# A change to a kernel

A Trainium2 kernel in raw Bass for eight cores. Each change is traced through the code before it is run; then its result is given, and at the end why.

## The inputs

From the reference program:

~~~python
kernel_name = 'mk_prb_d1_jaxref_1024_a71427'
def setup_inputs(seed: int = 0):
    np.random.seed(seed)
    _w = jnp.asarray
    def _L0_attn_setup():
        import jax, jax.numpy as jnp
        import numpy as np
        H = 1024
        NH = 16
        HD = H // NH
        key = jax.random.key(seed)
        ks = jax.random.split(key, 9)
        s = 0.02
        return {'hidden_states': jax.random.normal(ks[0], (2, 2048, H), dtype=jnp.float32), 'Wq': jax.random.normal(ks[1], (H, H), dtype=jnp.float32) * s, 'bq': jnp.zeros((H,), dtype=jnp.float32), 'Wk': jax.random.normal(ks[2], (H, H), dtype=jnp.float32) * s, 'bk': jnp.zeros((H,), dtype=jnp.float32), 'Wv': jax.random.normal(ks[3], (H, H), dtype=jnp.float32) * s, 'bv': jnp.zeros((H,), dtype=jnp.float32), 'Wo': jax.random.normal(ks[4], (H, H), dtype=jnp.float32) * s, 'bo': jnp.zeros((H,), dtype=jnp.float32)}
    _L0_attn_in = _L0_attn_setup()
    def _L0_ffn_setup():
        import jax, jax.numpy as jnp
        import numpy as np
        B, N, D = (4, 2048, 1024)
        SPARSITY = 0.01
        key = jax.random.key(seed)
        k1, k2, k3 = jax.random.split(key, 3)
        x = jax.random.normal(k1, (B, N, D), dtype=jnp.float32)
        spatial = jax.random.normal(k2, (D, D), dtype=jnp.float32) * 0.02
        freq = jnp.fft.fft(spatial, axis=-1)
        k = int(D * SPARSITY)
        mag = jnp.abs(freq)
        kth = jax.lax.top_k(mag, k)[0][:, -1:]
        w_sparse = jnp.where(mag >= kth, freq, 0.0 + 0j)
        bias = jax.random.normal(k3, (D,), dtype=jnp.float32) * 0.01
        return {'x': x, 'w_freq_real': jnp.real(w_sparse).astype(jnp.float32), 'w_freq_imag': jnp.imag(w_sparse).astype(jnp.float32), 'bias': bias}
    _L0_ffn_in = _L0_ffn_setup()
    _d = {
        "L0_attn_hidden_states": _L0_attn_in["hidden_states"],
        "L0_attn_Wq": _L0_attn_in["Wq"],
        "L0_attn_bq": _L0_attn_in["bq"],
        "L0_attn_Wk": _L0_attn_in["Wk"],
        "L0_attn_bk": _L0_attn_in["bk"],
        "L0_attn_Wv": _L0_attn_in["Wv"],
        "L0_attn_bv": _L0_attn_in["bv"],
        "L0_attn_Wo": _L0_attn_in["Wo"],
        "L0_attn_bo": _L0_attn_in["bo"],
        "L0_ffn_w_freq_real": _L0_ffn_in["w_freq_real"],
        "L0_ffn_w_freq_imag": _L0_ffn_in["w_freq_imag"],
        "L0_ffn_bias": _L0_ffn_in["bias"],
    }
    _x0 = _d["L0_attn_hidden_states"]
    _d["L0_attn_hidden_states"] = jax.random.normal(jax.random.fold_in(jax.random.key(seed), 1), (8, 4096, 1024), dtype=_x0.dtype)
    del _x0
    return _d
~~~

## The kernel

This version passes the check below.

~~~python
import contextlib
import numpy as np
import concourse.bass as bass
import concourse.mybir as mybir
from concourse.bass_utils import run_bass_kernel_spmd
F32 = mybir.dt.float32
F16 = mybir.dt.float16
AF = mybir.ActivationFunctionType
ALU = mybir.AluOpType
T = 4096
D = 1024
NPAIR = 8
NG = 64
NST = 16
NSTEP = NG * NST
NTT = T // 128
NP = 5
LN64 = float(np.log(64.0))
SLOTS_A_STEP = 2.65
CREDIT_MAX = 3.5
CHORE_A_STEP = 0.6
NXH = 7
AHEAD = 5
FIRST_F = 20
EARLY_Q = (56, 57, 58, 59)
def pair_of(g):
    return g // 8
def d1_kinds(cp):
    return [("D1", cp + 2 * c, a) for a in range(8) for c in range(2)]
def d2_kinds(r):
    return [("D2", r, b, pp) for b in range(2) for pp in range(2)]
class Plan:
    def __init__(self):
        self.jobs = []
        self.head = []
        self.slots = []
        self.done = []
        self.chores = []
        self.chore_ord = {}
        self.z_at = {}
        self.tail = []
        self.fil_ord = {}
        self.con_ord = {}
        self.where = {}
        self.bank = {}
        self.before = {}
        self.last_bank = 1
        self.holder = [None, None]
        self._build()
    @staticmethod
    def n_slots(kind):
        return {"V": 16, "F": 9, "D1": 4, "D2": 8, "O1": 6, "O2": 2}.get(kind[0], 8)
    @staticmethod
    def cost(kind):
        return 0.5 if kind[0] in ("V", "D2") else 1.0
    def _begin(self, kind):
        self.jobs.append(kind)
        j = len(self.jobs) - 1
        self.where[kind] = j
        self.bank[j] = 1 - self.last_bank
        if kind[0] != "Z":
            self.last_bank = self.bank[j]
        self.before[j] = self.holder[self.bank[j]]
        self.holder[self.bank[j]] = j
        return j
    def _end(self, j):
        if self.jobs[j][0] != "Z":
            self.fil_ord[j] = len(self.fil_ord)
        self.con_ord[j] = len(self.con_ord)
    def _build(self):
        for b in range(8):
            here = []
            for kind in ([("K", 0, b)] + ([("Q", b)] if b < 2 else [])
                         + [("V", 0, 2 * b), ("V", 0, 2 * b + 1)]):
                j = self._begin(kind)
                self._end(j)
                here.append(j)
            self.head.append(here)
        todo = []
        dft = []
        for cp in range(2):
            todo += [("U", cp, a, i) for a in range(8) for i in range(6 if cp else 4)]
            dft += d1_kinds(cp)
            for c in range(2):
                todo += [("W", cp + 2 * c, i) for i in range(10)]
                dft += d2_kinds(cp + 2 * c)
        back = dft + [("V", 1, b) for b in range(16)]
        back += [("F", r) for r in range(FIRST_F)]
        back += [("V", 2, b) for b in range(16)]
        back += [("F", r) for r in range(FIRST_F, 64)]
        back += [("V", 3, b) for b in range(16)]
        first = []
        ended_at, chore_at = {}, {}
        now, at, credit, time = None, 0, 0.0, 0.0
        def job_ready(kind, s):
            if kind[0] == "D1":
                cp = kind[1] % 2
                return chore_at.get(("U", cp, kind[2], 5 if cp else 3), s) < s - 2
            if kind[0] == "D2":
                return chore_at.get(("W", kind[1], 9), s) < s - 3
            if kind[0] == "Q" and kind[1] in EARLY_Q:
                return ended_at.get(("V", 3, 15), s) < s
            return True
        def chore_ready(c, s):
            if c[0] == "U":
                if c[2] >= 2:
                    need = [("D1", c[1], c[2] - 2), ("D1", c[1] + 2, c[2] - 2)]
                else:
                    need = d1_kinds(0)[-4:] if c[1] else []
                n = 8 * c[1] + c[2]
                if n >= 9 and ended_at.get(("D2", 2, 1, 1), s) > s - 4:
                    return False
                if n >= 2 and chore_at.get(("U", *divmod(n - 2, 8), 1), s) > s - 4:
                    return False
            else:
                need = d1_kinds(c[1] % 2)
                if c[1] >= 2:
                    need = need + d2_kinds(c[1] - 2)
                elif c[1] == 1:
                    need = need + d2_kinds(2)
            return all(ended_at.get(k, s) < s for k in need)
        for s in range(NSTEP):
            g, d = divmod(s, NST)
            p, qs = divmod(g, 8)
            if d == 0:
                if g == 48:
                    first += [("K", 7, 0), ("K", 7, 1)] + [("Q", i) for i in EARLY_Q]
                    back += [("O1", i) for i in range(64)]
                if g + 2 < NG and g + 2 not in EARLY_Q:
                    first.append(("Q", g + 2))
                if p < 6 or (p == 6 and qs >= 2):
                    first.append(("K", p + 1, qs))
            if p == 7 and qs >= 1 and d == 4:
                back = [("O2", 8 * (qs - 1) + i) for i in range(8)] + back
            if s >= NST - 1:
                credit = min(credit + SLOTS_A_STEP, CREDIT_MAX)
                time = min(time + CHORE_A_STEP, 1.5)
            mine = []
            while todo and chore_ready(todo[0], s) and time > 0.0:
                c = todo.pop(0)
                time -= 0.7 if c[0] == "W" and c[2] < 6 else 0.42
                chore_at[c] = s
                self.chore_ord[c] = len(self.chore_ord)
                mine.append(c)
            self.chores.append(mine)
            here, ended = [], []
            while now is not None or first or back:
                if now is None:
                    pick = next((q for q in (first, back) if q and job_ready(q[0], s)), None)
                    if pick is None:
                        break
                    now, at = self._begin(pick.pop(0)), 0
                kind = self.jobs[now]
                if credit < self.cost(kind):
                    break
                credit -= self.cost(kind)
                here.append((now, at))
                at += 1
                if at == self.n_slots(kind):
                    self._end(now)
                    ended.append(now)
                    ended_at[kind] = s
                    now = None
            self.slots.append(here)
            self.done.append(ended)
            if d == 0 and g >= 1:
                self.z_at[s] = self._begin(("Z", g - 1))
                self._end(self.z_at[s])
        assert not todo
        assert now is None or self.jobs[now][0][0] == "O"
        self.open_at_end = (now, at)
        self.z_last = self._begin(("Z", NG - 1))
        self._end(self.z_last)
        if now is not None:
            self._end(now)
            self.tail.append(now)
        for kind in back + [("O2", 56 + i) for i in range(8)]:
            j = self._begin(kind)
            self._end(j)
            self.tail.append(j)
        self.ended_at = ended_at
        self.rows = [k for k in self.jobs if k[0] in ("F", "O1", "O2")]
        self.row_of = {k: n for n, k in enumerate(self.rows)}
        assert len(self.rows) == 192
        for r in range(64):
            assert self.row_of[("F", r)] + NXH <= self.row_of[("O1", r)]
            assert self.row_of[("O1", r)] + NXH <= self.row_of[("O2", r)]
        for g in range(2, NG):
            assert ended_at[("Q", g)] < NST * g - 2
        for p in range(1, 8):
            assert ended_at[("K", p, 7)] < 8 * NST * p - 2
        for v in range(1, 4):
            for i in range(16):
                assert ended_at[("V", v, i)] < 16 * NST * v + i - 2
def build_nc():
    plan = Plan()
    jobs = plan.jobs
    nc = bass.Bass("TRN2", target_bir_lowering=False, dynamic_dma_scratch_size=8192)
    x_d = nc.dram_tensor("x", [T, D], F32, kind="ExternalInput").ap()
    wq_d = nc.dram_tensor("wq", [128, 8, 1024], F32, kind="ExternalInput").ap()
    wk_d = nc.dram_tensor("wk", [128, 8, 1024], F32, kind="ExternalInput").ap()
    wv_d = nc.dram_tensor("wv", [128, 4, 2048], F32, kind="ExternalInput").ap()
    wo_d = nc.dram_tensor("wo", [128, 8, 1024], F32, kind="ExternalInput").ap()
    bqk_d = nc.dram_tensor("bqkT", [128, 16], F32, kind="ExternalInput").ap()
    bo_d = nc.dram_tensor("bo_row", [1, D], F32, kind="ExternalInput").ap()
    fb_d = nc.dram_tensor("fb_row", [1, D], F32, kind="ExternalInput").ap()
    bv_d = nc.dram_tensor("bv_row", [4, 512], F32, kind="ExternalInput").ap()
    wr_d = nc.dram_tensor("wr", [128, 8, 1024], F32, kind="ExternalInput").ap()
    wi_d = nc.dram_tensor("wi", [128, 8, 1024], F32, kind="ExternalInput").ap()
    tw_d = nc.dram_tensor("twid", [128, 6144], F16, kind="ExternalInput").ap()
    ident_d = nc.dram_tensor("ident", [128, 128], F16, kind="ExternalInput").ap()
    eb_d = nc.dram_tensor("eb", [128, 128], F16, kind="ExternalInput").ap()
    one_d = nc.dram_tensor("ones", [128, 64], F16, kind="ExternalInput").ap()
    out_d = nc.dram_tensor("out", [T, D], F32, kind="ExternalOutput").ap()
    part_d = nc.dram_tensor("part_scr", [64, 128, 512], F32, kind="Internal").ap()
    def sb(name, cols, dt=F16):
        return nc.alloc_sbuf_tensor(name, [128, cols], dt).ap()
    XNT = sb("xnt", 8 * T)
    SL = sb("slots", 9 * 4096)
    KB = sb("kbuf", 2 * 4096)
    QB = sb("qbuf", 3 * 512)
    PB = sb("pbuf", NP * 2048)
    PSB = sb("psum_p", 2 * 2048)
    WKB = sb("wkb", 2 * 1024)
    WQB = sb("wqb", 2 * 1024)
    WVB = sb("wvb", 2048)
    XH = sb("xh", NXH * 512, F32)
    RT = sb("rt", 512, F32)
    R16 = sb("r16", 16, F32)
    BVB = sb("bvb", 512)
    BZ = sb("bz", 1024)
    EB = sb("ebt", 128)
    ID = sb("identt", 128)
    ONE = sb("onest", 64)
    BQK = sb("bqkt", 16, F32)
    ST = sb("st", 2 * 12, F32)
    MV = sb("mv", 8 * 2, F32)
    LNV = sb("lnv", 8, F32)
    RSTD = sb("rstd", 8, F32)
    EPSB = sb("epsb", 1, F32)
    def slot(i):
        return SL[:, i * 4096:(i + 1) * 4096]
    def ot(p):
        return slot(8 if p == 0 else p - 1)
    def pbuf(s):
        return PB[:, (s % NP) * 2048:(s % NP + 1) * 2048]
    def psb(g):
        return PSB[:, (g % 2) * 2048:(g % 2 + 1) * 2048]
    def qbuf(g):
        if g in EARLY_Q:
            return WVB[:, (g - EARLY_Q[0]) * 512:(g - EARLY_Q[0] + 1) * 512]
        return QB[:, (g % 3) * 512:(g % 3 + 1) * 512]
    def kbuf(p):
        return KB[:, (p % 2) * 4096:(p % 2 + 1) * 4096]
    def xh(n):
        return XH[:, (n % NXH) * 512:(n % NXH + 1) * 512]
    MM = SL[:, 6 * 4096:8 * 4096]
    GB = SL[:, 2 * 4096:4 * 4096]
    TMP = SL[:, 4 * 4096:4 * 4096 + 2048]
    TW = SL[:, 4 * 4096 + 2048:6 * 4096]
    WB = [WVB, TMP]
    xh16 = XH.bitcast(F16)
    EO = [xh16[:, i * 512:(i + 1) * 512] for i in range(2)]
    UB = xh16[:, 1024:3072]
    x_a = SL[:, 2 * 4096:5 * 4096].bitcast(F32)
    XT = [x_a[:, i * 1024:(i + 1) * 1024] for i in range(6)]
    XN = [SL[:, 5 * 4096 + i * 1024:5 * 4096 + (i + 1) * 1024] for i in range(4)]
    def ub(c, a):
        return UB[:, ((a % 2) * 2 + c) * 512:((a % 2) * 2 + c + 1) * 512]
    def tw(r, cc):
        return TW[:, (2 * r + cc) * 768:(2 * r + cc + 1) * 768]
    def gq(c, q):
        return GB[:, c * 4096 + q * 1024:c * 4096 + (q + 1) * 1024]
    def vq(c, rho):
        return {0: gq(c, 0), 1: TMP[:, 0:1024], 2: gq(c, 1), 3: TMP[:, 1024:2048]}[rho]
    def part(ap, m):
        return ap.rearrange("p (c m k) -> p m c k", c=2, m=2)[:, m]
    ps = [nc.alloc_psum_tensor(f"pS{i}", [128, 1024], F32).ap() for i in range(2)]
    po = [nc.alloc_psum_tensor(f"pO{i}", [128, 512], F32).ap() for i in range(2)]
    pf = [nc.alloc_psum_tensor(f"pF{i}", [128, 512], F32).ap() for i in range(2)]
    ptr = po[1].bitcast(F16)
    with contextlib.ExitStack() as stack:
        def sem(name):
            return stack.enter_context(nc.semaphore(name))
        s_con = sem("consts_in")
        s_tw = sem("twiddles_in")
        s_x = [sem(f"x_in{i}") for i in range(6)]
        s_w = [sem(f"wf_in{i}") for i in range(2)]
        s_wk = [sem(f"wk_in{i}") for i in range(2)]
        s_wq = [sem(f"wq_in{i}") for i in range(2)]
        s_wv = sem("wv_in")
        s_wo = sem("wo_in")
        s_hl = [sem(f"half_in{i}") for i in range(NXH)]
        s_hs = [sem(f"half_out{i}") for i in range(NXH)]
        s_ms = sem("memsets")
        s_st = sem("stats")
        s_rs = sem("rstd")
        s_xn = sem("xn")
        s_tp = sem("transposed")
        s_xt = sem("xnt")
        s_dft = sem("dft_sums")
        s_id = sem("identity_in")
        s_bz = sem("bias_rows_in")
        s_sc = sem("scores")
        s_ex = sem("exps")
        s_pv = sem("pv")
        s_add = sem("adds")
        s_z = sem("sums")
        s_nrm = sem("norm")
        s_fil = sem("filler")
        s_con2 = sem("consumed")
        blk = stack.enter_context(nc.Block())
        def adds_at(s):
            g, d = divmod(s, NST)
            return g * (NST - 1) + max(d, 1)
        @blk.tensor
        def _(te):
            def transposes(t):
                te.wait_ge(s_xn, t + 1)
                if t >= 1:
                    te.wait_ge(s_xt, t)
                for j in range(8):
                    at = 512 * (j % 2) + j // 2
                    last = te.transpose(ptr[:, j * 128:(j + 1) * 128],
                                        XN[t % 4][:, at:at + 509:4], ID)
                last.then_inc(s_tp, 1)
            def filler(j, i):
                kind = jobs[j]
                b = pf[plan.bank[j]]
                if i == 0 and plan.before[j] is not None:
                    te.wait_ge(s_con2, plan.con_ord[plan.before[j]] + 1)
                end = i == plan.n_slots(kind) - 1
                if kind[0] == "K":
                    p, tb = kind[1:]
                    if i == 0 and tb == 0:
                        te.wait_ge(s_wk[p % 2], (p // 2 + 1) * 16)
                    w = WKB[:, (p % 2) * 1024 + i * 128:(p % 2) * 1024 + (i + 1) * 128]
                    mm = te.matmul(b, w, XNT[:, i * T + tb * 512:i * T + (tb + 1) * 512],
                                   start=(i == 0), stop=end)
                elif kind[0] == "Q":
                    p, tb = divmod(kind[1], 8)
                    if i == 0 and tb == 0:
                        te.wait_ge(s_wq[p % 2], (p // 2 + 1) * 16)
                    w = WQB[:, (p % 2) * 1024 + i * 128:(p % 2) * 1024 + (i + 1) * 128]
                    mm = te.matmul(b, w, XNT[:, i * T + tb * 512:i * T + (tb + 1) * 512],
                                   start=(i == 0), stop=end)
                elif kind[0] == "V":
                    v, tt = kind[1:]
                    if i == 0 and tt == 0:
                        te.wait_ge(s_wv, (v + 1) * 48)
                    t, k = 2 * tt + i // 8, i % 8
                    mm = te.matmul(b[:, (i // 8) * 256:(i // 8 + 1) * 256],
                                   XNT[:, k * T + t * 128:k * T + (t + 1) * 128],
                                   WVB[:, k * 256:(k + 1) * 256],
                                   start=(k == 0), stop=(k == 7), skip_group_check=True)
                elif kind[0] == "F":
                    t, h = divmod(kind[1], 2)
                    if i == 0 and kind[1] == 0:
                        te.wait_ge(s_con2, plan.con_ord[plan.where[("D2", 3, 1, 1)]] + 1)
                    if i < 8:
                        mm = te.matmul(b, XNT[:, i * T + t * 128:i * T + (t + 1) * 128],
                                       MM[:, i * 1024 + h * 512:i * 1024 + (h + 1) * 512],
                                       start=(i == 0), stop=False)
                    else:
                        mm = te.matmul(b, EB, BZ[:, h * 512:(h + 1) * 512], start=False, stop=True)
                elif kind[0] == "D1":
                    r, a = kind[1:]
                    m, cc = divmod(i, 2)
                    if i == 0:
                        te.wait_ge(s_tw, 16)
                        te.wait_ge(s_dft, plan.chore_ord[("U", r % 2, a, 5 if r % 2 else 3)] + 1)
                    u = ub(r // 2, a)
                    mm = te.matmul(b, u[:, (2 * m + cc) * 128:(2 * m + cc + 1) * 128],
                                   tw(r, cc)[:, m * 256:m * 256 + 512], start=(i == 0), stop=end)
                elif kind[0] == "D2":
                    r, nb, pp = kind[1:]
                    h, i2 = divmod(i, 4)
                    m, cc = divmod(i2, 2)
                    if i == 0:
                        te.wait_ge(s_dft, plan.chore_ord[("W", r, 9)] + 1)
                    v = vq(r // 2, 2 * pp + h)
                    col = cc * 512 + m * 256 + nb * 128
                    mm = te.matmul(b[:, h * 256:(h + 1) * 256], v[:, col:col + 128],
                                   tw(2 * pp + h, cc)[:, m * 256:(m + 1) * 256],
                                   start=(i2 == 0), stop=(i2 == 3), skip_group_check=True)
                else:
                    t, h = divmod(kind[1], 2)
                    first, count = (0, 6) if kind[0] == "O1" else (6, 2)
                    if i == 0:
                        te.wait_ge(s_wo, 16)
                        te.wait_ge(s_nrm, 3 * 48 if kind[0] == "O1" else 3 * (57 + t // 4))
                    c = first + i
                    mm = te.matmul(b, ot(c)[:, t * 128:(t + 1) * 128],
                                   XNT[:, c * T + h * 512:c * T + (h + 1) * 512],
                                   start=(i == 0), stop=end)
                if end:
                    mm.then_inc(s_fil, 1)
            def scores(u):
                g, kc = divmod(u, 32)
                p = pair_of(g)
                if kc == 0:
                    te.wait_ge(s_con2, plan.con_ord[plan.where[("Q", g)]] + 1)
                    if g % 8 == 0 and g > 0:
                        te.wait_ge(s_con2, plan.con_ord[plan.where[("K", p, 7)]] + 1)
                if g == 0 and kc % 4 == 0:
                    te.wait_ge(s_con2, plan.con_ord[plan.where[("K", 0, kc // 4)]] + 1)
                if u >= 2:
                    te.wait_ge(s_ex, u - 1)
                k, q, b = kbuf(p), qbuf(g), ps[u % 2]
                te.matmul(b[:, 0:512], k[0:64, kc * 128:(kc + 1) * 128], q[0:64, :],
                          start=True, stop=True)
                te.matmul(b[:, 512:1024], k[64:128, kc * 128:(kc + 1) * 128], q[64:128, :],
                          start=True, stop=True, tile_position=(64, 0)).then_inc(s_sc, 1)
            def values(u):
                g, kc = divmod(u, 32)
                p = pair_of(g)
                if kc == 0:
                    if g >= 2:
                        te.wait_ge(s_nrm, 3 * (g - 1))
                    if g == 1:
                        te.wait_ge(s_xt, NTT)
                if g % 16 == 0 and kc % 2 == 0:
                    te.wait_ge(s_con2, plan.con_ord[plan.where[("V", p // 2, kc // 2)]] + 1)
                v, b = slot(p)[:, kc * 128:(kc + 1) * 128], po[g % 2]
                e = pbuf(u // 2)[:, (u % 2) * 1024:(u % 2 + 1) * 1024]
                te.matmul(b[0:64, :], v[:, 0:64], e[:, 0:512], start=(kc == 0), stop=(kc == 31),
                          skip_group_check=True)
                mm = te.matmul(b[64:128, :], v[:, 64:128], e[:, 512:1024], start=(kc == 0),
                               stop=(kc == 31), tile_position=(0, 64), skip_group_check=True)
                if u % 2 == 1:
                    mm.then_inc(s_pv, 1)
            def sums(j):
                g = jobs[j][1]
                b, e = pf[plan.bank[j]], psb(g)
                te.wait_ge(s_con2, plan.con_ord[plan.before[j]] + 1)
                te.wait_ge(s_add, adds_at(NST * g + NST - 1))
                te.matmul(b[0:64, :], ONE, e[:, 0:512], start=True, stop=False, skip_group_check=True)
                te.matmul(b[64:128, :], ONE, e[:, 512:1024], start=True, stop=False,
                          tile_position=(0, 64), skip_group_check=True)
                te.matmul(b[0:64, :], ONE, e[:, 1024:1536], start=False, stop=True,
                          skip_group_check=True)
                te.matmul(b[64:128, :], ONE, e[:, 1536:2048], start=False, stop=True,
                          tile_position=(0, 64), skip_group_check=True).then_inc(s_z, 1)
            def step(s):
                if s + 1 < NSTEP:
                    scores(2 * s + 2)
                for j, i in plan.slots[s]:
                    filler(j, i)
                if s + 1 < NSTEP:
                    scores(2 * s + 3)
                elif s >= 0:
                    te.wait_ge(s_ex, 2 * NSTEP)
                if s >= 0:
                    values(2 * s)
                    values(2 * s + 1)
                if s in plan.z_at:
                    sums(plan.z_at[s])
            te.wait_ge(s_id, 16)
            for t in range(4):
                transposes(t)
            te.wait_ge(s_con, 3 * 16)
            te.wait_ge(s_bz, 2 * 16)
            for b in range(8):
                te.wait_ge(s_xt, 4 * b + 4)
                for j in plan.head[b]:
                    for i in range(plan.n_slots(jobs[j])):
                        filler(j, i)
                if b == 0:
                    scores(0)
                    scores(1)
                else:
                    step(2 * b - 1)
                if b < 7:
                    transposes(4 * b + 4)
                step(2 * b)
                if b < 7:
                    for t in range(4 * b + 5, 4 * b + 8):
                        transposes(t)
            for s in range(15, NSTEP):
                step(s)
            now, at = plan.open_at_end
            sums(plan.z_last)
            for j in plan.tail:
                for i in range(at if j == now else 0, plan.n_slots(jobs[j])):
                    filler(j, i)
        @blk.scalar
        def _(sc):
            sc.dma_start(out=ID, in_=ident_d).then_inc(s_id, 16)
            sc.dma_start(out=EB, in_=eb_d).then_inc(s_con, 16)
            sc.dma_start(out=ONE, in_=one_d).then_inc(s_con, 16)
            sc.dma_start(out=BQK, in_=bqk_d).then_inc(s_con, 16)
            def rstd(t):
                c = t % 8
                sc.wait_ge(s_st, 3 * (t + 1))
                sc.activation(LNV[:, c:c + 1], MV[:, 2 * c + 1:2 * c + 2], AF.Ln,
                              bias=EPSB).then_inc(s_rs, 1)
                sc.wait_ge(s_rs, 2 * t + 1)
                if t >= 8:
                    sc.wait_ge(s_xn, t - 7)
                sc.activation(RSTD[:, c:c + 1], LNV[:, c:c + 1], AF.Exp,
                              scale=-0.5).then_inc(s_rs, 1)
            def exps(u):
                s = u // 2
                if u % 2 == 0 and s >= NP:
                    sc.wait_ge(s_pv, s - NP + 1)
                    sc.wait_ge(s_add, adds_at(s - NP))
                sc.wait_ge(s_sc, u + 1)
                sc.activation(pbuf(s)[:, (u % 2) * 1024:(u % 2 + 1) * 1024], ps[u % 2], AF.Exp,
                              bias=-LN64, scale=0.125).then_inc(s_ex, 1)
            sc.wait_ge(s_ms, 2)
            rstd(0)
            rstd(1)
            for t in range(NTT):
                if t + 2 < NTT:
                    rstd(t + 2)
                sc.wait_ge(s_tp, t + 1)
                sc.activation(XNT.rearrange("p (j t) -> p j t", j=8)[:, :, t * 128:(t + 1) * 128],
                              ptr.rearrange("p (j t) -> p j t", j=8),
                              AF.Copy).then_inc(s_xt, 1)
                if t % 4 == 3:
                    exps(t - 3)
                    exps(t - 2)
                elif t % 4 == 0 and t >= 4:
                    exps(t - 2)
                    exps(t - 1)
            for u in range(30, 2 * NSTEP):
                exps(u)
        @blk.vector
        def _(v):
            v.memset(BZ, 0.0).then_inc(s_ms, 1)
            v.memset(EPSB, 1e-5).then_inc(s_ms, 1)
            def stats(t):
                x, c = XT[t % 6], t % 8
                v.wait_ge(s_x[t % 6], (t // 6 + 1) * 16)
                o = ST[:, (t % 2) * 12:(t % 2 + 1) * 12]
                v.bn_stats(o[:, 0:6], x[:, 0:512]).then_inc(s_st, 1)
                v.bn_stats(o[:, 6:12], x[:, 512:1024]).then_inc(s_st, 1)
                v.wait_ge(s_st, 3 * t + 2)
                if t >= 8:
                    v.wait_ge(s_xn, t - 7)
                v.bn_aggr(MV[:, 2 * c:2 * c + 2], o).then_inc(s_st, 1)
            def consume(j):
                kind, b = jobs[j], pf[plan.bank[j]]
                v.wait_ge(s_fil, plan.fil_ord[j] + 1)
                if kind[0] == "K":
                    p, tb = kind[1:]
                    op = v.tensor_scalar(kbuf(p)[:, tb * 512:(tb + 1) * 512], b,
                                         BQK[:, 8 + p:9 + p], None, ALU.add)
                elif kind[0] == "Q":
                    p = kind[1] // 8
                    op = v.tensor_scalar(qbuf(kind[1]), b, BQK[:, p:p + 1], None, ALU.add)
                elif kind[0] == "V":
                    g2, tt = kind[1:]
                    dst = SL[:, 2 * g2 * 4096:(2 * g2 + 2) * 4096].rearrange(
                        "p (r k c) -> p k r c", r=2, k=32)[:, 2 * tt:2 * tt + 2]
                    op = v.tensor_tensor(dst, b.rearrange("p (k r c) -> p k r c", k=2, r=2),
                                         BVB.rearrange("p (k r c) -> p k r c", k=2, r=2), ALU.add)
                elif kind[0] == "D1":
                    r, a = kind[1:]
                    q, cc = divmod(a, 2)
                    op = v.tensor_copy(gq(r // 2, q)[:, cc * 512:(cc + 1) * 512], b)
                elif kind[0] == "D2":
                    r, nb, pp = kind[1:]
                    jm = 2 * r + nb
                    dst = MM[:, jm * 1024:(jm + 1) * 1024].rearrange(
                        "p (k r) -> p r k", r=4)[:, 2 * pp:2 * pp + 2]
                    op = v.tensor_scalar_mul(dst, b.rearrange("p (r k) -> p r k", r=2), 1.0 / D)
                else:
                    n = plan.row_of[kind]
                    v.wait_ge(s_hl[n % NXH], (n // NXH + 1) * 16)
                    op = v.tensor_tensor(xh(n), b, xh(n), ALU.add)
                op.then_inc(s_con2, 1)
            def chore(c):
                n = plan.chore_ord[c]
                if n >= 1:
                    v.wait_ge(s_dft, n)
                if c[0] == "U":
                    cp, a, i = c[1:]
                    n = 8 * cp + a
                    ws = WB[n % 2].rearrange("p (m q c) -> p m q c", m=2, q=4)
                    if i == 0:
                        v.wait_ge(s_w[n % 2], 32 * (n // 2 + 1))
                    if i < 2:
                        if i == 0 and (cp or a >= 2):
                            prev = ("D1", cp + 2, a - 2) if a >= 2 else ("D1", 2, 6 + a)
                            v.wait_ge(s_fil, plan.fil_ord[plan.where[prev]] + 1)
                        op = v.tensor_tensor(EO[i].rearrange("p (m c) -> p m c", m=2),
                                             ws[:, :, i], ws[:, :, i + 2],
                                             ALU.subtract if cp else ALU.add)
                    elif cp == 0:
                        op = v.tensor_tensor(ub(i - 2, a), EO[0], EO[1],
                                             ALU.subtract if i == 3 else ALU.add)
                    else:
                        k, m = divmod(i - 2, 2)
                        op = v.tensor_tensor(ub(k, a)[:, m * 256:(m + 1) * 256],
                                             EO[0][:, m * 256:(m + 1) * 256],
                                             EO[1][:, (1 - m) * 256:(2 - m) * 256],
                                             ALU.add if k == m else ALU.subtract)
                else:
                    r, i = c[1:]
                    k = r // 2
                    t0, t1 = TMP[:, 0:1024], TMP[:, 1024:2048]
                    if i == 0 and r:
                        prev = ("D2", {2: 0, 1: 2, 3: 1}[r], 1, 1)
                        v.wait_ge(s_fil, plan.fil_ord[plan.where[prev]] + 1)
                    if i == 0:
                        v.wait_ge(s_con2, plan.con_ord[plan.where[("D1", r % 2 + 2, 7)]] + 1)
                    if i < 4:
                        lo, hi = gq(k, i // 2), gq(k, i // 2 + 2)
                        op = v.tensor_tensor(hi if i % 2 else (t1 if i else t0), lo, hi,
                                             ALU.subtract if i % 2 else ALU.add)
                    elif i < 6:
                        op = v.tensor_tensor(gq(k, i - 4), t0, t1,
                                             ALU.subtract if i == 5 else ALU.add)
                    else:
                        w, m = divmod(i - 6, 2)
                        op = v.tensor_tensor(part((t1 if w else t0), m), part(gq(k, 2), m),
                                             part(gq(k, 3), 1 - m),
                                             ALU.add if w == m else ALU.subtract)
                op.then_inc(s_dft, 1)
            def norm(j):
                g = jobs[j][1]
                p, qs = divmod(g, 8)
                v.wait_ge(s_z, g + 1)
                v.transpose(RT, pf[plan.bank[j]]).then_inc(s_con2, 1)
                v.wait_ge(s_con2, plan.con_ord[j] + 1)
                v.reciprocal(R16, RT[:, 0:512:32]).then_inc(s_nrm, 1)
                v.wait_ge(s_nrm, 3 * g + 1)
                v.transpose(RT.rearrange("p (b c) -> p b c", c=32),
                            R16.unsqueeze(2).to_broadcast([128, 16, 32])).then_inc(s_nrm, 1)
                v.wait_ge(s_nrm, 3 * g + 2)
                v.wait_ge(s_pv, NST * (g + 1))
                v.tensor_tensor(ot(p)[:, qs * 512:(qs + 1) * 512], po[g % 2], RT,
                                ALU.mult).then_inc(s_nrm, 1)
            def add(s):
                g, d = divmod(s, NST)
                if d == 1:
                    v.wait_ge(s_ex, 2 * s + 2)
                    if g >= 2:
                        v.wait_ge(s_z, g - 1)
                    v.tensor_tensor(psb(g), pbuf(s - 1), pbuf(s), ALU.add).then_inc(s_add, 1)
                elif d > 1:
                    v.wait_ge(s_ex, 2 * s + 2)
                    v.wait_ge(s_add, adds_at(s) - 1)
                    v.tensor_tensor(psb(g), psb(g), pbuf(s), ALU.add).then_inc(s_add, 1)
            def normed(t):
                c = t % 8
                v.wait_ge(s_rs, 2 * t + 2)
                if t >= 4:
                    v.wait_ge(s_tp, t - 3)
                v.tensor_scalar(XN[t % 4], XT[t % 6], MV[:, 2 * c:2 * c + 1], RSTD[:, c:c + 1],
                                ALU.subtract, ALU.mult).then_inc(s_xn, 1)
            def first_jobs(b):
                if b == 0:
                    v.wait_ge(s_con, 3 * 16)
                    v.wait_ge(s_wv, 48)
                for j in plan.head[b]:
                    consume(j)
            stats(0)
            stats(1)
            for t in range(NTT):
                b, k = divmod(t, 4)
                if t + 2 < NTT:
                    stats(t + 2)
                normed(t)
                if b and k == 1:
                    first_jobs(b - 1)
                if b and k == 3:
                    add(2 * b - 2)
                if b >= 2 and k == 0:
                    add(2 * b - 3)
            first_jobs(7)
            add(13)
            add(14)
            for s in range(15, NSTEP):
                add(s)
                for j in plan.done[s]:
                    if jobs[j][0] == "V" and jobs[j][2] == 0:
                        v.wait_ge(s_wv, (jobs[j][1] + 1) * 48)
                    consume(j)
                for c in plan.chores[s]:
                    chore(c)
                if s in plan.z_at:
                    norm(plan.z_at[s])
            norm(plan.z_last)
            for j in plan.tail:
                consume(j)
        @blk.sync
        def _(sp):
            for t in range(NTT):
                if t >= 6:
                    sp.wait_ge(s_xn, t - 5)
                sp.dma_start(out=XT[t % 6], in_=x_d[t * 128:(t + 1) * 128, :]).then_inc(s_x[t % 6], 16)
            sp.wait_ge(s_tp, NTT)
            sp.dma_start(out=TW, in_=tw_d).then_inc(s_tw, 16)
            def tile(d, r):
                return d[(r // 2) * 128:(r // 2 + 1) * 128, (r % 2) * 512:(r % 2 + 1) * 512]
            def load(n):
                kind, r = plan.rows[n]
                if n >= NXH:
                    sp.wait_ge(s_hs[n % NXH], (n // NXH) * 16)
                sp.dma_start(out=xh(n), in_=tile(x_d, r) if kind == "F" else part_d[r]
                             ).then_inc(s_hl[n % NXH], 16)
            sp.wait_ge(s_fil, plan.fil_ord[plan.where[("D1", 3, 7)]] + 1)
            for n in range(AHEAD):
                load(n)
            for n in range(192):
                if n + AHEAD < 192:
                    load(n + AHEAD)
                kind, r = plan.rows[n]
                sp.wait_ge(s_con2, plan.con_ord[plan.where[(kind, r)]] + 1)
                sp.dma_start(out=tile(out_d, r) if kind == "O2" else part_d[r], in_=xh(n)
                             ).then_inc(s_hs[n % NXH], 16)
            for b in range(NXH):
                sp.wait_ge(s_hs[b], len(range(b, 192, NXH)) * 16)
        @blk.gpsimd
        def _(gp):
            def fil(kind):
                return plan.fil_ord[plan.where[kind]] + 1
            def load_wf(n):
                w = WB[n % 2]
                if n == 0:
                    gp.wait_ge(s_fil, fil(("V", 0, 15)))
                elif n == 1:
                    gp.wait_ge(s_tp, NTT)
                elif n == 9:
                    gp.wait_ge(s_fil, fil(("D2", 2, 1, 1)))
                if n >= 2:
                    cp, a = divmod(n - 2, 8)
                    gp.wait_ge(s_dft, plan.chore_ord[("U", cp, a, 1)] + 1)
                gp.dma_start(out=w[:, 0:1024], in_=wr_d[:, n % 8, :]).then_inc(s_w[n % 2], 16)
                gp.dma_start(out=w[:, 1024:2048], in_=wi_d[:, n % 8, :]).then_inc(s_w[n % 2], 16)
            def load_wk(p):
                if p >= 2:
                    gp.wait_ge(s_fil, fil(("K", p - 2, 7)))
                gp.dma_start(out=WKB[:, (p % 2) * 1024:(p % 2 + 1) * 1024],
                             in_=wk_d[:, p, :]).then_inc(s_wk[p % 2], 16)
            def load_wq(p):
                if p >= 2:
                    gp.wait_ge(s_fil, fil(("Q", 8 * (p - 2) + 7)))
                gp.dma_start(out=WQB[:, (p % 2) * 1024:(p % 2 + 1) * 1024],
                             in_=wq_d[:, p, :]).then_inc(s_wq[p % 2], 16)
            def load_wv(j):
                if j >= 1:
                    gp.wait_ge(s_fil, fil(("V", j - 1, 15)))
                    gp.wait_ge(s_con2, plan.con_ord[plan.where[("V", j - 1, 15)]] + 1)
                if j == 1:
                    gp.wait_ge(s_dft, plan.chore_ord[("U", 1, 7, 1)] + 1)
                gp.dma_start(out=WVB, in_=wv_d[:, j, :]).then_inc(s_wv, 16)
                for i in range(2):
                    gp.dma_start(out=BVB[:, i * 256:(i + 1) * 256],
                                 in_=bv_d[j:j + 1, i * 256:(i + 1) * 256].partition_broadcast(128)
                                 ).then_inc(s_wv, 16)
            load_wk(0)
            load_wq(0)
            load_wv(0)
            gp.wait_ge(s_ms, 1)
            gp.dma_start(out=BZ[0:1, :], in_=bo_d).then_inc(s_bz, 16)
            gp.dma_start(out=BZ[1:2, :], in_=fb_d).then_inc(s_bz, 16)
            load_wk(1)
            load_wq(1)
            load_wk(2)
            for n in range(16):
                load_wf(n)
            load_wv(1)
            for p in range(7):
                if 3 <= p + 2 < 8:
                    load_wk(p + 2)
                if p + 1 >= 2:
                    load_wq(p + 1)
                if p in (1, 3):
                    load_wv((p + 3) // 2)
            gp.wait_ge(s_fil, max(fil(("Q", 57)), fil(("V", 3, 15)), fil(("K", 7, 1)), fil(("F", 63))))
            gp.dma_start(out=XNT.rearrange("p (j t) -> p j t", j=8)[:, :, 0:1024],
                         in_=wo_d).then_inc(s_wo, 16)
    return nc
def _host_constants():
    m = np.arange(256, dtype=np.float64)
    tw = np.zeros((4, 2, 128, 768), np.float64)
    for r in range(4):
        for cc in range(2):
            dd = np.arange(128, dtype=np.float64) + 128 * cc
            ang = 2.0 * np.pi * np.outer(dd, 4 * m + r) / D
            tw[r, cc] = np.concatenate([np.cos(ang), np.sin(ang), -np.cos(ang)], axis=1)
    eb = np.zeros((128, 128), np.float16)
    eb[0:2, :] = 1.0
    return {"twid": np.ascontiguousarray(
                tw.astype(np.float32).astype(np.float16).transpose(2, 0, 1, 3).reshape(128, 6144)),
            "ident": np.eye(128, dtype=np.float16), "eb": eb,
            "ones": np.ones((128, 64), np.float16)}
def kernel(L0_attn_hidden_states, L0_attn_Wq, L0_attn_bq, L0_attn_Wk,
           L0_attn_bk, L0_attn_Wv, L0_attn_bv, L0_attn_Wo, L0_attn_bo,
           L0_ffn_w_freq_real, L0_ffn_w_freq_imag, L0_ffn_bias):
    f = np.float32
    x = np.ascontiguousarray(np.asarray(L0_attn_hidden_states, f))
    j, q = np.divmod(np.arange(D), 128)
    feature = 4 * ((j % 2) * 128 + q) + j // 2
    def by_column(w, n):
        return np.ascontiguousarray(
            np.asarray(w, f).T[feature].reshape(8, 128, n, D // n).transpose(1, 2, 0, 3).reshape(128, n, 8 * D // n))
    bqkT = np.ascontiguousarray(np.concatenate(
        [np.asarray(L0_attn_bq, f).reshape(8, 128).T,
         np.asarray(L0_attn_bk, f).reshape(8, 128).T], axis=1))
    bv = np.asarray(L0_attn_bv, f).reshape(4, 1, 256)
    shared = {
        "wq": by_column(L0_attn_Wq, 8), "wk": by_column(L0_attn_Wk, 8),
        "wv": by_column(L0_attn_Wv, 4),
        "wo": np.ascontiguousarray(np.asarray(L0_attn_Wo, f).T.reshape(8, 128, D).transpose(1, 0, 2)),
        "bqkT": bqkT,
        "bo_row": np.asarray(L0_attn_bo, f).reshape(1, D),
        "fb_row": np.asarray(L0_ffn_bias, f).reshape(1, D),
        "bv_row": np.ascontiguousarray(np.broadcast_to(bv, (4, 2, 256)).reshape(4, 512)),
        "wr": np.ascontiguousarray(np.asarray(L0_ffn_w_freq_real, f)
                                   .reshape(8, 128, 8, 128).transpose(1, 2, 0, 3).reshape(128, 8, 1024)),
        "wi": np.ascontiguousarray(np.asarray(L0_ffn_w_freq_imag, f)
                                   .reshape(8, 128, 8, 128).transpose(1, 2, 0, 3).reshape(128, 8, 1024)),
        **_host_constants(),
    }
    in_maps = []
    for b in range(8):
        m = dict(shared)
        m["x"] = np.ascontiguousarray(x[b])
        in_maps.append(m)
    nc = build_nc()
    res = run_bass_kernel_spmd(nc, in_maps, core_ids=list(range(8)))
    out = np.stack([res.results[b]["out"] for b in range(8)], axis=0)
    return out.astype(np.float32)
~~~

## The check

Each version is built for the chip and then run in the instruction-level simulator with its race detector on. The run must end, and the outputs must be finite and agree with the reference within bounds. A version can fail by a data race, a semaphore race, a deadlock, NaN or inf, wrong values, a read of memory that it has not written, or a refusal by the build. The simulator fills memory that was never written with NaN and refuses most reads of bytes that still belong to an earlier tile.

## Change 1, to the kernel above

~~~diff
--- before.py
+++ after.py
@@ -19,6 +19,8 @@
 SLOTS_A_STEP = 2.65
 CREDIT_MAX = 3.5
 CHORE_A_STEP = 0.6
+POOL_A_STEP = 1.9
+ON_POOL = (0, 2, 4, 6, 8, 10, 12, 14)
 NXH = 7
 AHEAD = 5
 FIRST_F = 20
@@ -37,6 +39,7 @@
         self.done = []
         self.chores = []
         self.chore_ord = {}
+        self.pool_ord = {}
         self.z_at = {}
         self.tail = []
         self.fil_ord = {}
@@ -76,10 +79,12 @@
                 self._end(j)
                 here.append(j)
             self.head.append(here)
-        todo = []
+        todo, todo_pool = [], []
         dft = []
         for cp in range(2):
-            todo += [("U", cp, a, i) for a in range(8) for i in range(6 if cp else 4)]
+            for a in range(8):
+                mine = todo_pool if 8 * cp + a in ON_POOL else todo
+                mine += [("U", cp, a, i) for i in range(6 if cp else 4)]
             dft += d1_kinds(cp)
             for c in range(2):
                 todo += [("W", cp + 2 * c, i) for i in range(10)]
@@ -91,7 +96,7 @@
         back += [("V", 3, b) for b in range(16)]
         first = []
         ended_at, chore_at = {}, {}
-        now, at, credit, time = None, 0, 0.0, 0.0
+        now, at, credit, time, pool_time = None, 0, 0.0, 0.0, 0.0
         def job_ready(kind, s):
             if kind[0] == "D1":
                 cp = kind[1] % 2
@@ -135,6 +140,12 @@
             if s >= NST - 1:
                 credit = min(credit + SLOTS_A_STEP, CREDIT_MAX)
                 time = min(time + CHORE_A_STEP, 1.5)
+                pool_time = min(pool_time + POOL_A_STEP, 2.0)
+            while todo_pool and chore_ready(todo_pool[0], s) and pool_time > 0.0:
+                c = todo_pool.pop(0)
+                pool_time -= 1.2 if c[1] and c[3] >= 2 else 2.2
+                chore_at[c] = s
+                self.pool_ord[c] = len(self.pool_ord)
             mine = []
             while todo and chore_ready(todo[0], s) and time > 0.0:
                 c = todo.pop(0)
@@ -166,7 +177,7 @@
             if d == 0 and g >= 1:
                 self.z_at[s] = self._begin(("Z", g - 1))
                 self._end(self.z_at[s])
-        assert not todo
+        assert not todo and not todo_pool
         assert now is None or self.jobs[now][0][0] == "O"
         self.open_at_end = (now, at)
         self.z_last = self._begin(("Z", NG - 1))
@@ -261,6 +272,7 @@
     WB = [WVB, TMP]
     xh16 = XH.bitcast(F16)
     EO = [xh16[:, i * 512:(i + 1) * 512] for i in range(2)]
+    EOP = [xh16[:, 3072 + i * 512:3072 + (i + 1) * 512] for i in range(2)]
     UB = xh16[:, 1024:3072]
     x_a = SL[:, 2 * 4096:5 * 4096].bitcast(F32)
     XT = [x_a[:, i * 1024:(i + 1) * 1024] for i in range(6)]
@@ -299,6 +311,7 @@
         s_tp = sem("transposed")
         s_xt = sem("xnt")
         s_dft = sem("dft_sums")
+        s_dfp = sem("dft_sums_pool")
         s_id = sem("identity_in")
         s_bz = sem("bias_rows_in")
         s_sc = sem("scores")
@@ -310,6 +323,12 @@
         s_fil = sem("filler")
         s_con2 = sem("consumed")
         blk = stack.enter_context(nc.Block())
+        def wait_first_sum(eng, cp, a, i):
+            c = ("U", cp, a, i)
+            if c in plan.pool_ord:
+                eng.wait_ge(s_dfp, plan.pool_ord[c] + 1)
+            else:
+                eng.wait_ge(s_dft, plan.chore_ord[c] + 1)
         def adds_at(s):
             g, d = divmod(s, NST)
             return g * (NST - 1) + max(d, 1)
@@ -368,7 +387,7 @@
                     m, cc = divmod(i, 2)
                     if i == 0:
                         te.wait_ge(s_tw, 16)
-                        te.wait_ge(s_dft, plan.chore_ord[("U", r % 2, a, 5 if r % 2 else 3)] + 1)
+                        wait_first_sum(te, r % 2, a, 5 if r % 2 else 3)
                     u = ub(r // 2, a)
                     mm = te.matmul(b, u[:, (2 * m + cc) * 128:(2 * m + cc + 1) * 128],
                                    tw(r, cc)[:, m * 256:m * 256 + 512], start=(i == 0), stop=end)
@@ -727,7 +746,7 @@
                     gp.wait_ge(s_fil, fil(("D2", 2, 1, 1)))
                 if n >= 2:
                     cp, a = divmod(n - 2, 8)
-                    gp.wait_ge(s_dft, plan.chore_ord[("U", cp, a, 1)] + 1)
+                    wait_first_sum(gp, cp, a, 1)
                 gp.dma_start(out=w[:, 0:1024], in_=wr_d[:, n % 8, :]).then_inc(s_w[n % 2], 16)
                 gp.dma_start(out=w[:, 1024:2048], in_=wi_d[:, n % 8, :]).then_inc(s_w[n % 2], 16)
             def load_wk(p):
@@ -745,12 +764,37 @@
                     gp.wait_ge(s_fil, fil(("V", j - 1, 15)))
                     gp.wait_ge(s_con2, plan.con_ord[plan.where[("V", j - 1, 15)]] + 1)
                 if j == 1:
-                    gp.wait_ge(s_dft, plan.chore_ord[("U", 1, 7, 1)] + 1)
+                    wait_first_sum(gp, 1, 7, 1)
                 gp.dma_start(out=WVB, in_=wv_d[:, j, :]).then_inc(s_wv, 16)
                 for i in range(2):
                     gp.dma_start(out=BVB[:, i * 256:(i + 1) * 256],
                                  in_=bv_d[j:j + 1, i * 256:(i + 1) * 256].partition_broadcast(128)
                                  ).then_inc(s_wv, 16)
+            def first_sums(cp, a, i):
+                n = plan.pool_ord[("U", cp, a, i)]
+                if n >= 1:
+                    gp.wait_ge(s_dfp, n)
+                n = 8 * cp + a
+                ws = WB[n % 2].rearrange("p (m q c) -> p m q c", m=2, q=4)
+                if i == 0:
+                    gp.wait_ge(s_w[n % 2], 32 * (n // 2 + 1))
+                if i < 2:
+                    if i == 0 and (cp or a >= 2):
+                        prev = ("D1", cp + 2, a - 2) if a >= 2 else ("D1", 2, 6 + a)
+                        gp.wait_ge(s_fil, plan.fil_ord[plan.where[prev]] + 1)
+                    op = gp.tensor_tensor(EOP[i].rearrange("p (m c) -> p m c", m=2),
+                                         ws[:, :, i], ws[:, :, i + 2],
+                                         ALU.subtract if cp else ALU.add)
+                elif cp == 0:
+                    op = gp.tensor_tensor(ub(i - 2, a), EOP[0], EOP[1],
+                                         ALU.subtract if i == 3 else ALU.add)
+                else:
+                    k, m = divmod(i - 2, 2)
+                    op = gp.tensor_tensor(ub(k, a)[:, m * 256:(m + 1) * 256],
+                                         EOP[0][:, m * 256:(m + 1) * 256],
+                                         EOP[1][:, (1 - m) * 256:(2 - m) * 256],
+                                         ALU.add if k == m else ALU.subtract)
+                op.then_inc(s_dfp, 1)
             load_wk(0)
             load_wq(0)
             load_wv(0)
@@ -760,8 +804,18 @@
             load_wk(1)
             load_wq(1)
             load_wk(2)
+            load_wf(0)
+            load_wf(1)
             for n in range(16):
-                load_wf(n)
+                cp, a = divmod(n, 8)
+                if n in ON_POOL:
+                    first_sums(cp, a, 0)
+                    first_sums(cp, a, 1)
+                if n + 2 < 16:
+                    load_wf(n + 2)
+                if n in ON_POOL:
+                    for i in range(2, 6 if cp else 4):
+                        first_sums(cp, a, i)
             load_wv(1)
             for p in range(7):
                 if 3 <= p + 2 < 8:
~~~

### Trace

**Step 1, hunks in order.**
- Constants `POOL_A_STEP`, `ON_POOL`: even n = 8·cp+a are chosen.
- `pool_ord`: a new order table.
- `todo` is split: even-n U chores go to `todo_pool`, odd-n U and all W stay in `todo`.
- `pool_time` and a second planning loop fill `chore_at` and `pool_ord`.
- The final assert covers both lists.
- `EOP`: f16 columns 3072 to 4096 of `XH`.
- `s_dfp`: a new semaphore.
- `wait_first_sum`: picks `s_dfp` or `s_dft`. It replaces the waits in D1, `load_wf` and `load_wv(1)`.
- `first_sums` on gpsimd: reads `WB`, writes `EOP` and `ub`.
- The gpsimd stream interleaves `load_wf` with `first_sums`.

**Step 2, plan tables.** `todo_pool` is filled cp 0 with a = 0, 2, 4, 6, then cp 1 with the same, i ascending. The gpsimd loop over n issues i = 0, 1, then 2 up to 4 or 6. So `pool_ord` equals program order: U(0,0,·) is 0 to 3, U(0,2,0) is 4, U(1,0,0) is 16, U(1,6,5) is 39. Apart from `chore`, which gets only Vector's own chores, every remaining index `plan.chore_ord[("U",...)]` is inside `wait_first_sum`, which tests `c in plan.pool_ord` first. No KeyError. `chore_ord` still counts only Vector chores in Vector order, so `v.wait_ge(s_dft, n)` stays exact.

**Step 3, do the plan's asserts still hold?** Vector work falls from about 57 units to 16.8 + 23.5 = 40, at 0.6 a step. Pool spends 8.8 or 9.2 per n at 1.9 a step, about 4.7 steps, beside Vector's 2.8 or 4.2 for the odd n. Earlier a pair took 5.6 or 8.4 steps in series. D1 jobs become ready no later in this estimate, so the V, Q and K deadlines should keep their slack. The exact plan was not run by hand; a small doubt stays. `chore_ready` looks up `("U", n-2, 1)`, same parity and hence same list, so neither list blocks itself.

**Step 4, EOP bytes.** `xh(n)` is 1024 f16 columns, so EO is slot 0, UB slots 1 and 2, EOP slot 3. `XH` has 7168 f16 columns, so this is in bounds. Who else touches slot 3? SP's `load(3)`, after `sp.wait_ge(s_fil, ... ("D1", 3, 7) ...)`. EOP's last reader is U(1,6,5); D1(1,6) waits `s_dfp` for it, and TensorE issues D1(3,7) later. The Trainium skill's TensorE page says matmuls start and complete in program order, so the chain from the Pool read to the SP write is closed.

**Step 5, are consecutive Pool sums ordered among themselves?** The GPSIMD page of the Trainium skill warns that consecutive Pool instructions are no barrier between the Q7 cores. `first_sums` has `if n >= 1: gp.wait_ge(s_dfp, n)`, with n the pool ordinal. U(0,0,2) waits for 2, so both EOP halves are written. U(0,2,0) waits for 4, so U(0,0,3) has finished reading EOP[0]. The last, ordinal 39, waits for 39. First reads of EOP always follow its writes.

**Step 6, UB shared by two engines.** `ub(c,a)` uses `a % 2`: Pool's even a writes columns 0 to 1023 of UB, Vector's odd a writes the rest. Overwrite: U(0,2,0) waits the filler count of D1(2,0); U(1,0,0) takes `("D1", 2, 6 + a)` = D1(2,6), the last reader of that half. D1(0,6) precedes it on TensorE. U(1,6,0) waits D1(3,4). Disjoint and ordered.

**Step 7, weight buffers.** Even n lives in WVB and is now read only by Pool; odd n lives in TMP and is read only by Vector.
- `load_wf(2)` follows `first_sums(0,0,1)` and waits `s_dfp` ≥ 2, so both reads of WVB are done.
- `load_wf(3)` waits `s_dft` for U(0,1,1).
- `load_wf(9)` waits U(0,7,1) and D2(2,1,1), the last TMP reader of the W phase.
- W(0) writes TMP after U(0,7,1), both on Vector and serialised by `s_dft`.

`s_w[n%2]` rises by 32 per load, and the next load of that parity starts only after the reader that waited for `32 * (n // 2 + 1)`. No two loads mix counts.

**Step 8, load_wv(1).** It overwrites WVB, but its wait names U(1,7,1), a Vector chore reading TMP. WVB's last readers are U(1,6,0) and U(1,6,1), on Pool, which `s_dft` does not cover. Is that a race? Before `load_wv(1)`, the same gpsimd stream runs `first_sums(1, 6, 2)`, whose `gp.wait_ge(s_dfp, n)` has n = `pool_ord[("U",1,6,2)]` = 36. Both readers (ordinals 34 and 35) have then completed, so the DMA is issued behind them.

**Step 9, deadlock through the gpsimd stream order.** `load_wf(9)` at n = 7 sits before `first_sums(1,0,·)`, while the plan may place U(1,0) before D2(2,1,1). Does D2(2,1,1) need U(1,0)? D2(2) needs W(2), which needs D1(0,·) and D1(2,·), hence cp 0 sums only. D1(1,0) comes after D2(2,1,1) in `dft`, so TensorE stalls there at most for a while.

Middle trip: first_sums(0,4) stands behind `load_wf(5)`, which waits Vector's U(0,3,1). D1(0,4) follows D1(2,3), which needs U(0,3) already, so TensorE never holds back that Vector chore.

Other direction: Vector's U(1,3,0) needs `load_wf(11)`, which is behind U(1,0,5) on Pool. U(1,3) was planned after D1(3,1), behind D1(1,0), which already needed it. U(1,1,0) needs `load_wf(9)`, whose waits the plan requires finished (`n >= 9`).

Last trip: n = 14 follows `load_wf(15)`, which waits U(1,5,1); D1(1,6) follows D1(1,5). No cycle.

**Step 10, later loads.** `load_wq(2)` for Q(16), queued at step 224, and `load_wk(3)` for step 256 now follow first_sums(1,6,5) and U(1,7,1). By step 3's rate the U chores end near step 130 to 150. V(1,0) must end before 254 and stands behind D2(3), which forces U well ahead. Q(16) therefore does not trap the stream.

**Step 11, legality.** Pool operands are f16 SBUF tiles from partition 0; `ws[:, :, i]` is [128, 2, 256] and matches EOP's view. Cross-half reads `(1 - m) * 256` stay within 512. No PSUM operand is used. The arithmetic mirrors the Vector version, so values match. The SBUF total is unchanged.

**Step 12, weighing.** No fault was found. The riskiest new access is `load_wv(1)` over WVB, whose named wait covers only the other engine; `gp.wait_ge(s_dfp, n)` inside the following sums of U(1,6) closes it. What remains is doubt about plan asserts not computed exactly. A pass is expected.

Verdict before the run: it passes the check (chance of passing: 90 in 100).

### Result

The version deadlocked.

~~~text
DeadlockException: Deadlock detected!
simulate(): machine quiescent with 5 timeline(s) still parked — deadlock:
  Core 0: PL waits for PE, PE waits for PL.
  Core 0: PL is stuck at I-27743 (EventSemaphore, just before kernel.py:828): filler (Sem146) is 284 and must be >= 287. PE I-11741 (Matmult, kernel.py:412) would add 1, but comes 29 instructions after I-11712, where PE is stuck; 147 more instructions would add to it.
  Core 0: PE is stuck at I-11712 (EventSemaphore, just before kernel.py:412): wo_in (Sem115) is 0 and must be >= 16. PL I-27744 (DMACopy, kernel.py:828) would add 16, but comes 1 instruction after I-27743, where PL is stuck.
  Core 0: SP is stuck at I-27041 (EventSemaphore, just before kernel.py:731): consumed (Sem147) is 332 and must be >= 333. DVE I-25464 (TensorTensor, kernel.py:590) would add 1, but comes 8 instructions after I-25456, where DVE is stuck; 163 more instructions would add to it.
  Core 0: ACT is stuck at I-20269 (EventSemaphore, just before kernel.py:527): scores (Sem140) is 1557 and must be >= 1558. PE I-11717 (Matmult, kernel.py:431) would add 1, but comes 5 instructions after I-11712, where PE is stuck; 490 more instructions would add to it.
  Core 0: DVE is stuck at I-25456 (EventSemaphore, just before kernel.py:664): exps (Sem141) is 1557 and must be >= 1558. ACT I-20270 (Activation, kernel.py:527) would add 1, but comes 1 instruction after I-20269, where ACT is stuck; 490 more instructions would add to it.
~~~

## Trying a fix

PE stands at wo_in in step 777 (its next score is number 1557 = 2s + 3), before an O1 job; PL issues that load only at filler 287. Before O1(0) the plan has 58 K, 50 Q, 64 V, 64 F, 32 D1 and 16 D2 jobs: 284, the filler value. Q(56) and Q(57) come next, so Q(57) is job 287 and cannot run before O1(0). The cause is `< s` for EARLY_Q: in the step in which V(3,15) ends, Q(56) is still refused, and with credit left `back` gives O1(0). The new lists under `todo_pool` changed the DFT readiness and so where in the plan V(3,15) ends. The repair must put every O1 behind Q(57); K(7,0) and K(7,1) precede it in `first`, F(63) and V(3,15) precede O1 in `back`. A gate in `job_ready` states this for any rate.

~~~diff
--- before.py
+++ after.py
@@ -106,4 +106,6 @@
             if kind[0] == "Q" and kind[1] in EARLY_Q:
                 return ended_at.get(("V", 3, 15), s) < s
+            if kind[0] == "O1":
+                return ("Q", 57) in ended_at
             return True
         def chore_ready(c, s):
~~~

In the step in which V(3,15) ends, neither head is ready, the loop breaks and the credit carries over; Q(56) and Q(57) follow, then the load of wo can pass its filler wait before PE reaches any O1. Each row r keeps its order F, O1, O2, and the pending Q(50) moves no later in estimate. Remaining risk: a deadline assert or bank order shifted by the gate, or a fault past step 777 that the deadlock hid. Both look small. Chance of passing: 90 in 100.

The patched version passed the check.

The pass bears out the order fault, on the simulator only, not on a chip. "with credit left `back` gives O1(0)" names a condition that the planner does not set: `self._begin(pick.pop(0))` runs before `if credit < self.cost(kind)`, so O1(0) begins with or without credit. The gate cures this, since one job runs at a time. It gives up an O1 start before Q(57) ends. Testing `("V", 3, 15) in ended_at` for early Q might serve too; no run tried it.

## Why change 1 failed

Whatever the TensorE queue needs from a load must not depend on a job queued behind the wait for that load. The rule comes from the code: queue order plus two semaphore waits, `te.wait_ge(s_wo, 16)` and the filler wait before the wo load. A chip would hang too.

Before the change these lines were protected only by where the plan let V(3,15) end: not in a step where Q(56) headed `first` and O1(0) headed `back`.

The trace in hindsight. Step 3 went wrong first: "D1 jobs become ready no later in this estimate, so the V, Q and K deadlines should keep their slack". The first half is false in the planner: U(0,0,3) moves from step 17 to step 18, so D1(0,0) becomes ready at step 21 instead of 20. The deadline asserts did hold, since the version was built, but the step assumed that an altered plan is safe if they hold. No assert relates O1 to Q(57) or to the wo load.

Step 9's "No cycle" covered only the weight and U-sum waits, and step 10 stopped at `load_wq` and `load_wk`. No step visited `gp.wait_ge(s_fil, max(fil(("Q", 57)), ...` against `te.wait_ge(s_wo, 16)`. Step 12's "What remains is doubt about plan asserts not computed exactly" is therefore false as well: this order was open, and no assert tests it.

The printed code shows the window: `back += [("O1", i) for i in range(64)]` at g = 48, `return True` for O1, and the strict `< s` on early Q. Whether it opens needs the deterministic credit arithmetic carried to step 777. The patched version closes it in `job_ready` and leaves the Pool sums as the change made them.

To carry over. When a change shifts a static schedule, list every wait in the emitted streams that names a planned job and check that the planner enforces or asserts that order, since asserts on a few deadlines leave the other orders to timing.
